# A change to a kernel

A Trainium2 kernel in raw Bass. Each change is traced through the code before it is run; then its result is given, and at the end why.

## The kernel

This version passes the check below. Parts that the changes do not touch are left out, as marked.

~~~python
import concourse.bass as bass
from concourse import mybir
from contextlib import ExitStack
F32 = mybir.dt.float32
F32R = mybir.dt.float32r
BF16 = mybir.dt.bfloat16
I32 = mybir.dt.int32
U32 = mybir.dt.uint32
ALU = mybir.AluOpType
ACT = mybir.ActivationFunctionType
AX = mybir.AxisListType.X
BANKS = 8
EPS = 1e-5
def flamingo_kernel(nc: bass.Bass, t, out: bass.AP):
    B, TOK, C = t["x"].shape
    SK = t["ctx_1024"].shape[1]
    INNER = t["L0_xattn_w_q"].shape[1]
    DH = 64
    H = INNER // DH
    CH = INNER // 128
    N = B * TOK
    HALF = N // 2
    HB = B // 2
    KHALF = HB * SK
    SCALE0 = float(DH) ** -0.5
    SCALE1 = float(C) ** -0.5
    E = t["L0_ffn_w1"].shape[0]
# ... lines 28 to 30 left out
    HC1 = HID1 // 128
    R1 = t["L1_ffn_Wr1"].shape[1]
    HG = 4
    GROUPS = H // HG
    STEPS = B * GROUPS
    TILES = 2 * HALF // 128 + E - 1
# ... lines 37 to 42 stand in the diff
    LT, LPV, LY = 3, 4, 7
    X0, X0N = "x", "x normed"
    schedule = []
# ... lines 46 to 71 stand in the diff
    unit_at = {unit: u for u, unit in enumerate(units)}
    chunks_of = {1: HC0, 3: HC1}
    def add_units(mine, between):
        rest = list(between)
# ... lines 76 to 120 left out
    def with_gaps(items, after):
        return [part for item in items for part in ([[item], []] if item[0] in after else [[item]])]
    rest = add_units(expert_units(1, 0)[n_tail:], one_by_one(
        [("stats", 1, 1), ("xhat", 1, 1), ("k1", 0), ("xT", 1, 1), ("logits", 1, 1), ("top", 1, 1), ("v1", 0),
         ("hot", 1, 1), ("weights", 1, 1), ("k1", 1), ("v1", 1), ("wT", 1, 1), ("b2", 1, 1)]))
    attend1 = {p: with_gaps(norm_items(2, p) + [("q1", p), ("s1", p), ("pT1", p), ("o1", p)], ("xhat", "s1"))
# ... lines 127 to 156 stand in the diff
    fill_at = {}
    fills_of_bank = [0] * BANKS
    def plan(key, bank):
        fill_at[key] = (bank, fills_of_bank[bank])
# ... lines 161 to 166 left out
    for item in schedule:
        if item[0] in FILLS and 0 <= step < STEPS + LY - 1:
# ... lines 169 to 171 left out
        elif item[0] in FILLS:
            plan(item, turn % 6)
            turn += 1
        elif item[0] in ("down", "dnt"):
# ... lines 176 to 188 left out
    with ExitStack() as ctx:
        def sb(name, shape, dt=F32):
            return ctx.enter_context(nc.sbuf_tensor(f"{name}_sb", shape, dt))
        def sem(name):
            return ctx.enter_context(nc.semaphore(name))
        bank = [ctx.enter_context(nc.psum_tensor(f"bank{i}", [128, 512], F32)) for i in range(BANKS)]
        bank_full = [sem(f"bank_full{i}") for i in range(BANKS)]
        bank_read = [sem(f"bank_read{i}") for i in range(BANKS)]
        def ps(key):
            return bank[fill_at[key][0]]
        def full(key):
            return bank_full[fill_at[key][0]]
        def read(key):
            return bank_read[fill_at[key][0]]
        def wait_full(eng, key):
            b, n = fill_at[key]
            eng.wait_ge(bank_full[b], n + 1)
        def wait_read(eng, key):
            b, n = fill_at[key]
            eng.wait_ge(bank_read[b], n + 1)
# ... lines 209 to 217 left out
        xhat = sb("xhat", [128, B, C])
        xnT = sb("xnT", [C, N])
# ... lines 220 to 229 left out
        b2_0 = sb("b2_0", [E, C])
        b2_1 = sb("b2_1", [E, C])
# ... lines 232 to 238 stand in the diff
        bv_row = sb("bv_row", [SK, C])
        bs2_row = sb("bs2_row", [128, C])
# ... lines 241 to 245 left out
        ident = sb("ident", [128, 128])
        iota_e = sb("iota_e", [128, E])
        minus_half = sb("minus_half", [128, B])
        stats = sb("stats", [128, B, 6])
# ... lines 250 to 252 left out
        logits = sb("logits", [128, B, E])
# ... lines 254 to 257 left out
        top = sb("top", [128, B, 8])
# ... lines 259 to 272 left out
        hot = sb("hot", [128, 2, B, E])
# ... lines 274 to 276 left out
        p0_ring = sb("p0", [128, 4, HG, SK])
        negmax = sb("negmax", [128, 2, HG])
        sum0 = sb("sum0", [128, 2, HG])
        recip0 = sb("recip0", [128, 2, HG])
        p0 = [p0_ring[:, (i + 2) % 4] for i in range(4)]
# ... lines 282 to 284 left out
        with ExitStack() as turn1:
            qT = sb1("qT", [128, CH, N])
# ... lines 287 to 290 left out
        tile_w1_0 = sb("tile_w1", [C, TILES, HID1])
        xs_0 = sb("xs_0", [128, TILES, C])
        be1 = sb("be1", [E, HID1])
        before_m = sb("before_m", [128, 128], BF16)
        ones_m = sb("ones_m", [128, 128], BF16)
# ... lines 296 to 304 stand in the diff
        slot_of = sb("slot_of", [128, HB, E])
# ... lines 306 to 311 stand in the diff
        tile_hot = sb("tile_hot", [E, TILES])
        bias_t = sb("bias_t", [128, 2, HC1, TILES])
        comb_w = sb("comb_w", [128, B, 2])
        hT = sb("hT", [128, 2, HC1, HALF])
# ... lines 316 to 319 left out
        pT1 = sb("pT1", [SK, B, 128])
# ... lines 321 to 331 left out
        xs_1 = w_kv[:, 0:TILES * C].rearrange("p (j c) -> p j c", c=C)
        x_rows = (xs_0[:], xs_1)
        y_of = [home.rearrange("p (k b c) -> p k b c", k=2, c=C)
                for home in (w_out[:].rearrange("p k c -> p (k c)"), w_q[:, :])]
# ... lines 336 to 342 stand in the diff
        split_turn = {0: 0, 1: 2, 3: 4}
        parts = {
# ... lines 345 to 351 left out
        for name in ("ctx_0", "ctx_1", "x", "w_v", "w_k", "w_q", "w_out", "cols", "w1", "w2", "we1", "we2", "wqkv1",
                     "router", "rows", "b_out", "gates", "be1", "xs_clear"):
            loaded[name] = sem(f"loaded_{name}")
        zeroed = sem("zeroed")
        ident_ready = sem("ident_ready")
        consts_ready = sem("consts_ready")
        exps0_ready = sem("exps0_ready")
        bias0_ready = sem("bias0_ready")
        recip_ready = sem("recip_ready")
        tanh_ready = sem("tanh_ready")
        dve_chain = sem("dve_chain")
        pool_chain = sem("pool_chain")
        var_ready = sem("var_ready")
        rstd_ready = sem("rstd_ready")
        xhat_ready = sem("xhat_ready")
        probs_ready = sem("probs_ready")
        probs1_ready = sem("probs1_ready")
        hi_ready = sem("hi_ready")
        lo_ready_dve = sem("lo_ready_dve")
        lo_ready_pool = sem("lo_ready_pool")
        x_split = sem("x_split")
        ctx_split = sem("ctx_split")
        x_ready = sem("x_ready")
        router_in = sem("router_in")
        router_exp = sem("router_exp")
        weights_ready = sem("weights_ready")
        stored = sem("stored")
        w1_landed = [sem(f"w1_landed{j}") for j in range(TILES)]
        xs_landed = [sem(f"xs_landed{g}") for g in range(TGROUPS)]
        ys_stored = [sem(f"ys_stored{p}") for p in range(2)]
# ... lines 382 to 392 stand in the diff
        def half_of(p):
            if isinstance(p, tuple):
                return slice(*p)
            return slice(HB * p, HB * (p + 1))
# ... lines 397 to 400 left out
        def wait_loaded(eng, name):
            eng.wait_ge(loaded[name], 16 * LOAD_COUNT.get(name, 1))
        row = lambda v: v.rearrange("(a n) -> a n", a=1)
        @block.sync
        def _(sp):
            def load(dst, src, name):
                sp.dma_start(dst, src).then_inc(loaded[name], 16)
# ... lines 408 to 413 left out
            sp.wait_ge(zeroed, 1)
# ... lines 415 to 419 left out
            load(col_rows[BK:BK + 1, :], row(t["L1_xattn_bk"]), "cols")
            load(col_rows[BR1:BR1 + 1, 0:R1], row(t["L1_ffn_br1"]), "cols")
            load(gates[:, 0:2], bcast_rows(t["g_xattn"], 128), "gates")
            load(gates[:, 2:4], bcast_rows(t["g_ffn"], 128), "gates")
            load(gates[:, 4:5], bcast_rows(t["L0_xattn_gate"], 128), "gates")
# ... lines 425 to 457 stand in the diff
                    wait_read(sp, ("dnt", p, js.stop - 1))
# ... lines 459 to 469 stand in the diff
                sp.wait_ge(x_ready, i + 1)
                sp.dma_start(out[i], x[:, i, :]).then_inc(stored, 16)
# ... lines 472 to 478 stand in the diff
                                    base=0, pattern=[[-1, 128]], channel_multiplier=1).then_inc(ident_ready, 1)
            nc.gpsimd.memset(minus_half[:], -0.5).then_inc(consts_ready, 1)
# ... lines 481 to 487 stand in the diff
                (bv_row[:], bcast_rows(t["L1_xattn_bv"], SK), "rows"),
                (bs2_row[:], bcast_rows(t["L1_ffn_bs2"], 128), "rows"),
# ... lines 490 to 501 left out
            for item in schedule:
# ... lines 503 to 513 left out
                elif item[0] == "attend" and 0 <= item[1] - 1 < STEPS:
                    j = item[1] - 1
                    pool.wait_ge(recip_ready, j + 1)
                    nc.gpsimd.tensor_tensor(p0[j % 4], p0[j % 4], recip0[:, j % 2, :].unsqueeze(2)
                                            .broadcast_to([128, HG, SK]), ALU.mult).then_inc(probs_ready, 1)
                    if 8 <= j < len(late) + 4:
                        load(*late[j - 4])
                elif item[0] == "consts":
# ... lines 522 to 526 left out
                    nc.gpsimd.affine_select(out=before_m[:], in_=ones_m[:], compare_op=ALU.is_gt, fill=0.0,
                                            base=0, pattern=[[1, 128]], channel_multiplier=-1) \
                        .then_inc(tables_ready, 1)
                    nc.gpsimd.affine_select(out=lower_e[:], in_=lowers[:], compare_op=ALU.is_gt, fill=0.0,
                                            base=0, pattern=[[1, E], [-1, E]], channel_multiplier=0) \
# ... lines 532 to 538 stand in the diff
                    _, p, i = item
                    if i == 0:
                        pool.wait_ge(slots_ready, p + 1)
                        pool.wait_ge(loaded["xs_clear"], 32)
                    for k in range(2):
                        pool.indirect_dma_start(
                            out=xs_hbm[p], out_offset=bass.IndirectOffsetOnAxis(
                                ap=slots[:, p, k, i:i + 1].bitcast(U32), axis=0),
# ... lines 547 to 559 stand in the diff
                    norms += 1
                    pool.wait_ge(var_ready, norms)
# ... lines 562 to 564 left out
        def _(act):
            def copy_out(key, dst, src):
                wait_full(act, key)
                nc.scalar.copy(dst, src).then_inc(read(key), 1)
            shifted = 0
            gates_done = False
            for item in schedule:
# ... lines 572 to 582 left out
                elif kind == "k0" and item[2] == 1:
                    if not gates_done:
                        gates_done = True
                        wait_loaded(act, "gates")
                        nc.scalar.activation(tanhs[:], gates[:], ACT.Tanh).then_inc(tanh_ready, 1)
# ... lines 588 to 594 stand in the diff
                    if 0 <= j < STEPS:
                        if j >= 4:
                            wait_full(act, ("o0", (j - 4) | 1))
                        copy_out(("pT0", j), pT0[j % 4],
                                 ps(("pT0", j))[0:SK, :].rearrange("p (h q) -> p h q", h=HG))
                    j = i - LPV
                    if 0 <= j < STEPS and j % 2:
                        b, half = j // GROUPS, (j % GROUPS) // 2
                        if b >= 2:
                            wait_full(act, ("y0", b - 2))
                        copy_out(("o0", j), oT[:, b % 2, half * CH // 2:(half + 1) * CH // 2, :],
# ... lines 606 to 612 stand in the diff
                        if i >= 4:
# ... lines 614 to 620 stand in the diff
                    shifted += 1
                    act.wait_ge(router_in, shifted)
                    nc.scalar.activation(probs[:, bs], logits[:, bs], ACT.Exp).then_inc(router_exp, 1)
                elif kind == "top" and item[1] == 3:
                    bs = half_of(item[2])
                    shifted += 1
                    act.wait_ge(router_in, shifted)
                    nc.scalar.activation(small[:, bs], small2[:, bs], ACT.Exp, scale=0.5).then_inc(router_exp, 1)
# ... lines 629 to 636 left out
                elif kind == "r1":
                    p = item[1]
                    wait_full(act, item)
                    nc.scalar.activation(r1T[:, HALF * p:HALF * (p + 1)], ps(item)[0:R1, :], ACT.Relu,
                                         bias=cols[0:R1, BR1:BR1 + 1]).then_inc(read(item), 1)
                elif kind == "up":
                    _, n, p, e, c = item
                    u = unit_at[(n, p, e)]
                    if u >= 2:
                        wait_full(act, ("down", *units[u - 2]))
# ... lines 647 to 651 left out
                    nc.scalar.activation(hT[:, u % 2, c, :], ps(item)[:, :], ACT.Relu if n == 1 else ACT.Silu,
                                         bias=cols[:, col:col + 1]).then_inc(read(item), 1)
                elif kind == "upt":
                    _, p, j = item
                    u = TILES * p + j
                    if u >= RING:
                        wait_full(act, ("dnt", (u - RING) // TILES, (u - RING) % TILES))
                    if j == 0:
                        wait_read(act, ("bias", p))
# ... lines 661 to 664 left out
                    last.then_inc(read(item), 1)
        @block.vector
        def _(dve):
            chain = [0]
            def link(ins):
                chain[0] += 1
                ins.then_inc(dve_chain, 1)
                dve.wait_ge(dve_chain, chain[0])
            def copy_out(key, dst, src):
                wait_full(dve, key)
                nc.vector.tensor_copy(dst, src).then_inc(read(key), 1)
# ... lines 676 to 681 stand in the diff
                    s = ps(key)[:, 0:HG * SK].rearrange("p (h k) -> p h k", h=HG)
# ... lines 683 to 693 stand in the diff
                                                .broadcast_to([128, HG, SK]), ALU.subtract).then_inc(read(key), 1)
                j = i - 1
# ... lines 696 to 705 left out
                if 0 <= j < STEPS and j % GROUPS == GROUPS - 1:
                    b = j // GROUPS
                    key = ("y0", b)
                    wait_full(dve, key)
                    nc.vector.scalar_tensor_tensor(out=x[:, b, :], in0=ps(key)[:, 0:C], scalar=gA[:, 0:1],
                                                   in1=x[:, b, :], op0=ALU.mult, op1=ALU.add) \
                        .then_inc(read(key), 1)
                    wait_read(dve, key)
# ... lines 714 to 718 left out
            for item in schedule:
# ... lines 720 to 735 left out
                elif kind == "cols":
                    copy_out(item, cols[:], ps(item)[:, 0:ROWS])
# ... lines 738 to 744 stand in the diff
                    bs = half_of(p)
                    for b in range(bs.start, bs.stop):
                        last = nc.vector.bn_stats(stats[:, b, :], src[:, b, :])
                    link(last)
# ... lines 749 to 751 left out
                    nc.vector.tensor_scalar(veps[:, bs], mv[:, bs, 1], EPS, None, ALU.add).then_inc(var_ready, 1)
                elif kind == "xhat":
# ... lines 754 to 760 left out
                    if n == X0:
                        link(last)
                    else:
                        last.then_inc(xhat_ready, 1)
                elif kind == "xT":
# ... lines 766 to 773 stand in the diff
                                                cols[:, BETA:BETA + 1], ALU.mult, ALU.add).then_inc(read(item), 1)
                    else:
                        nc.vector.tensor_copy(dst, ps(item)[:, :]).then_inc(read(item), 1)
# ... lines 777 to 780 left out
                elif kind == "xbias":
                    if item[1] == 0:
# ... lines 783 to 785 left out
                        bias, gate, bs = b_out_row, gA[:, 0:1], slice(0, B)
                    else:
                        wait_loaded(dve, "rows")
                        bias, gate, bs = bs2_row, tanhs[:, 3:4], half_of(item[2])
# ... lines 790 to 794 left out
                elif kind == "logits":
# ... lines 796 to 798 left out
                    bias = (gate_b_row if n == 1 else br2_row)[:].unsqueeze(1).broadcast_to([128, HB, E])
                    wait_full(dve, item)
                    nc.vector.tensor_tensor(logits[:, bs], lg, bias, ALU.add).then_inc(read(item), 1)
# ... lines 802 to 824 left out
                elif kind == "hot":
                    _, n, p = item
                    bs = half_of(p)
                    link(nc.vector.tensor_copy(top_atf[:, bs], top_at[:, bs]))
                    for k in range(2):
                        last = nc.vector.tensor_tensor(
                            hot[:, k, bs], top_atf[:, bs, k:k + 1].broadcast_to([128, HB, E]),
# ... lines 832 to 838 stand in the diff
                    _, n, p = item
                    bs = half_of(p)
# ... lines 841 to 849 left out
                    for k in range(2):
                        last = nc.vector.tensor_tensor(hotw[:, k], hot[:, k, bs],
                                                       tw[:, bs, k:k + 1].broadcast_to([128, HB, E]), ALU.mult)
                    link(last)
                    link(nc.vector.tensor_tensor(wts[:, bs], hotw[:, 0], hotw[:, 1], ALU.add))
                    nc.vector.tensor_scalar(wts[:, bs], wts[:, bs], gate, None, ALU.mult).then_inc(weights_ready, 1)
                    weight_sets += 1
# ... lines 857 to 893 stand in the diff
                elif kind == "gT":
                    _, p, g = item
                    js = group_tiles(g)
                    turn_g = TGROUPS * p + g
                    if turn_g >= 2:
                        q, h = divmod(turn_g - 2, TGROUPS)
                        wait_full(dve, ("upt", q, group_tiles(h).stop - 1))
# ... lines 901 to 904 left out
                elif kind == "comb":
                    p = item[1]
                    dve.wait_ge(gathered[p], 16 * 2 * HB)
# ... lines 908 to 920 left out
                elif kind == "b2":
                    xs = x[:, half_of(item[2]), :].rearrange("p b c -> p (b c)")
                    wait_full(dve, item)
                    nc.vector.tensor_tensor(xs, ps(item)[:, :], xs, ALU.add).then_inc(read(item), 1)
                    wait_read(dve, item)
                elif kind == "k1":
                    p = item[1]
                    wait_full(dve, item)
                    nc.vector.tensor_scalar(k1T[:, KHALF * p:KHALF * (p + 1)], ps(item)[:, 0:KHALF],
                                            cols[:, BK:BK + 1], None, ALU.add).then_inc(read(item), 1)
                elif kind == "v1":
                    wait_full(dve, item)
                    nc.vector.tensor_tensor(v1[:, half_of(item[1]), :],
                                            ps(item)[0:SK, :].rearrange("p (b c) -> p b c", c=C),
                                            bv_row[:].unsqueeze(1).broadcast_to([SK, HB, C]), ALU.add) \
                        .then_inc(read(item), 1)
                elif kind == "q1":
                    p = item[1]
                    wait_full(dve, item)
                    nc.vector.tensor_scalar(q1T[:, HALF * p:HALF * (p + 1)], ps(item)[:, :],
                                            cols[:, BQ:BQ + 1], None, ALU.add).then_inc(read(item), 1)
                elif kind == "s1":
# ... lines 943 to 946 left out
                    nc.vector.tensor_tensor(p1[:, bs, :], s, small[:, bs].unsqueeze(2)
                                            .broadcast_to([128, HB, SK]), ALU.subtract).then_inc(read(item), 1)
                elif kind == "o1":
# ... lines 950 to 959 left out
                    last.then_inc(read(item), 1)
# ... lines 961 to 971 left out
        def _(pe):
            def attend(i):
# ... lines 974 to 989 left out
                if 0 <= m < STEPS:
                    key = ("pT0", m)
# ... lines 992 to 995 left out
                    last.then_inc(full(key), 1)
                m = i - LPV
                if 0 <= m < STEPS and m % 2:
                    key = ("o0", m)
# ... lines 1000 to 1011 left out
                    last.then_inc(full(key), 1)
                m = i - LY
                if 0 <= m < STEPS and m % GROUPS == GROUPS - 1:
                    b = m // GROUPS
                    key = ("y0", b)
# ... lines 1017 to 1024 left out
                    last.then_inc(full(key), 1)
            seen = set()
            def first(name):
# ... lines 1028 to 1041 left out
            for item in schedule:
                kind = item[0]
                key = item
# ... lines 1045 to 1052 left out
                if kind == "ctxT":
                    first(f"ctx_{item[1]}")
                    for i in range(HB):
                        last = nc.tensor.transpose(dst[:, SK * i:SK * (i + 1)], ctx_tok[:, HB * item[1] + i, :],
# ... lines 1057 to 1063 stand in the diff
                    wait_read(pe, ("ctxT", b // HB))
                    if b < 2:
# ... lines 1066 to 1091 left out
                elif kind == "logits":
                    _, n, p = item
                    first("router")
                    wait_read(pe, ("xT", n, p) if n == 1 else ("r1", p))
# ... lines 1096 to 1106 left out
                elif kind == "b2":
                    _, n, p = item
                    wait_read(pe, ("wT", n, p))
# ... lines 1110 to 1124 left out
                elif kind == "q1":
                    p = item[1]
                    wait_read(pe, ("xT", 2, p))
                    last = nc.tensor.matmul(dst[:, :], wqkv1[:, 0, :], xnT[:, HALF * p:HALF * (p + 1)],
                                            start=True, stop=True)
                elif kind == "s1":
                    p = item[1]
                    wait_read(pe, ("q1", p))
# ... lines 1133 to 1143 left out
                elif kind == "o1":
                    p = item[1]
                    wait_read(pe, ("pT1", p))
# ... lines 1147 to 1151 left out
                elif kind == "r1":
                    p = item[1]
                    first("router")
                    wait_read(pe, ("xT", 3, p))
# ... lines 1156 to 1177 left out
                elif kind == "bias":
                    p = item[1]
                    first("be1")
                    pe.wait_ge(tile_hot_ready, p + 1)
                    for c in range(HC1):
                        last = nc.tensor.matmul(dst[:, TILES * c:TILES * (c + 1)], be1[:, 128 * c:128 * (c + 1)],
# ... lines 1184 to 1190 stand in the diff
                    _, p, j = item
                    wait_read(pe, ("gT", p, j // TG))
                    pe.wait_ge(w1_landed[j], 16 * (p + 1))
                    at = xsT[:, (TGROUPS * p + j // TG) % 2, 128 * (j % TG):128 * (j % TG + 1)]
# ... lines 1195 to 1197 left out
                elif kind == "dnt":
# ... lines 1199 to 1201 left out
                    if j == 0:
                        pe.wait_ge(tile_e_ready, p + 1)
# ... lines 1204 to 1210 left out
                elif kind == "down":
# ... lines 1212 to 1215 left out
                    for c in range(chunks):
                        wait_read(pe, ("up", n, p, e, c))
# ... lines 1218 to 1240 left out
~~~

## The check

Each version is built for the chip and then run in the instruction-level simulator with its race detector on. The run must end, and the outputs must be finite and agree with the reference within bounds. A version can fail by a data race, a semaphore race, a deadlock, NaN or inf, wrong values, a read of memory that it has not written, or a refusal by the build. The simulator fills memory that was never written with NaN and refuses most reads of bytes that still belong to an earlier tile.

## Change 1, to the kernel above

~~~diff
--- before.py
+++ after.py
@@ -37,6 +37,7 @@
     TG = 4
     TGROUPS = -(-TILES // TG)
     SLOTS = TILES * 128
+    PAGES = HALF // 128
     RING = 3
     def group_tiles(g):
         return range(TG * g, min(TG * (g + 1), TILES))
@@ -46,26 +47,22 @@
     def expert_units(n, p):
         return [(n, p, e) for e in range(E)] if n == 1 else [(n, p, E)]
     def route_items(n, p):
-        head = [("logits", n, p), ("top", n, p), ("hot", n, p), ("weights", n, p)]
-        if n == 3:
-            head += [("rank", p), ("w1tiles", p), *(("scatter", p, i) for i in range(HB)), ("bias", p)]
-        return head + [("wT", n, p), ("b2", n, p)]
-    def tile_items(p, between, lag=2):
-        rest = list(between)
-        for j in range(TILES + lag):
-            if j < TILES:
-                if j == 0:
+        return [("logits", n, p), ("top", n, p), ("hot", n, p), ("weights", n, p), ("wT", n, p), ("b2", n, p)]
+    def tile_items(between, lag=2):
+        tiles = [(p, j) for p in range(2) for j in range(TILES)]
+        schedule.append(("gT", 0, 0))
+        for u in range(len(tiles) + lag):
+            if u < len(tiles):
+                p, j = tiles[u]
+                if j == 0 and p:
                     schedule.append(("gT", p, 0))
                 if j % TG == TG - 2 and j // TG + 1 < TGROUPS:
                     schedule.append(("gT", p, j // TG + 1))
                 schedule.append(("upt", p, j))
-            if rest:
-                schedule.extend(rest.pop(0))
-            if j >= lag:
-                schedule.append(("dnt", p, j - lag))
-            if rest:
-                schedule.extend(rest.pop(0))
-        return rest
+            schedule.extend(between.get((u, 0), []))
+            if u >= lag:
+                schedule.append(("dnt", *tiles[u - lag]))
+            schedule.extend(between.get((u, 1), []))
     def norm_items(n, p):
         return [("stats", n, p), ("xhat", n, p), ("xT", n, p)]
     units = expert_units(1, 0) + expert_units(1, 1) + expert_units(3, 0) + expert_units(3, 1)
@@ -127,30 +124,28 @@
                for p in range(2)}
     into_ff1 = {p: with_gaps(norm_items(3, p) + [("xbias", 3, p), ("r1", p), ("logits", 3, p), ("top", 3, p)],
                              ("xhat",)) for p in range(2)}
-    dispatch = {p: [[("hot", 3, p), ("weights", 3, p), ("rank", p), ("w1tiles", p)],
-                    [("scatter", p, i) for i in range(HB)] + [("bias", p), ("wT", 3, p)], [("b2", 3, p)]]
-                for p in range(2)}
     chain = [[]] + attend1[0] + into_ff1[0]
     chain = [(rest[k] if k < len(rest) else []) + items for k, items in enumerate(chain)]
     chain[2] = [("split", "we1", 0)] + chain[2]
     chain[0] = [("consts",)] + chain[0]
     rest = add_units(expert_units(1, 1), chain)
-    shared = expert_units(3, 0)[0]
     for items in rest:
         schedule.extend(items)
-    schedule.extend(("up", *shared, c) for c in range(HC1))
-    schedule.append(("down", *units[unit_at[shared] - 1]))
-    chain = [[]] + attend1[1] + into_ff1[1] + dispatch[1]
-    schedule.extend(dispatch[0][0])
-    schedule.extend(chain.pop(0) + chain.pop(0))
-    schedule.append(("down", *shared))
-    schedule.extend(dispatch[0][1] + dispatch[0][2] + chain.pop(0))
-    rest = tile_items(0, [items for item in chain for items in (item, [])])
-    rest = tile_items(1, rest + [[]] * 6 + [[("gather", 0), ("comb", 0)]])
-    shared = expert_units(3, 1)[0]
+    first, second = expert_units(3, 0)[0], expert_units(3, 1)[0]
+    scatters = {p: [("scatter", p, i) for i in range(HB)] for p in range(2)}
+    schedule += [("hot", 3, 0), ("up", *first, 0), ("up", *first, 1), ("rank", 0), ("down", *units[unit_at[first] - 1]),
+                 ("up", *first, 2), ("up", *first, 3), ("scatter", 0, 0), ("stats", 2, 1), *scatters[0][1:],
+                 ("tiles", 0), ("xhat", 2, 1), ("weights", 3, 0), ("down", *first), ("xT", 2, 1), ("bias", 0),
+                 ("q1", 1), ("wT", 3, 0), ("s1", 1), ("b2", 3, 0), ("yslots", 0), ("pT1", 1), ("o1", 1)]
+    chain = into_ff1[1] + [[("hot", 3, 1), ("rank", 1)], [*scatters[1], ("tiles", 1)], [("weights", 3, 1)],
+                           [("bias", 1), ("wT", 3, 1)], [("b2", 3, 1), ("yslots", 1)]]
+    between = {(k // 2, k % 2): items for k, items in enumerate(chain)}
+    between[TILES + 6, 0] = [("gather", 0)]
+    between[TILES + 12, 0] = [("comb", 0)]
+    tile_items(between)
     schedule.append(("gather", 1))
-    schedule.extend(("up", *shared, c) for c in range(HC1))
-    schedule.append(("down", *shared))
+    schedule.extend(("up", *second, c) for c in range(HC1))
+    schedule.append(("down", *second))
     schedule.append(("comb", 1))
     def by_scalar(item):
         return item[0] == "v0" or item[2] == 1 or (item[0] == "q0" and item[1] % 2 == 1)
@@ -232,7 +227,8 @@
         ROW_B1, ROW_BS1 = 0, E * HC0
         ROW_G = ROW_BS1 + HC1
         ROWS = ROW_G + 5
-        col_rows = sb("col_rows", [ROWS, 128])
+        col_rows_all = sb("col_rows", [128, 128])
+        col_rows, zero_rows = col_rows_all[0:ROWS], col_rows_all[64:128]
         cols = sb("cols", [128, ROWS])
         GAMMA, BETA, BQ, BK, BR1 = range(ROW_G, ROW_G + 5)
         b_out_row = sb("b_out_row", [128, C])
@@ -296,9 +292,9 @@
         lower_e = sb("lower_e", [128, E, E])
         iota_j = sb("iota_j", [128, TILES])
         iota_p = sb("iota_p", [128, 1])
-        filled = sb("filled", [128, TG])
+        filled = sb("filled", [128, PAGES])
         sel = sb("sel", [128, HB + 1, E], BF16)
-        more = sb("more", [128, E, TG])
+        more = sb("more", [128, E, PAGES])
         tiles_of = sb("tiles_of", [128, E])
         lowers = sb("lowers", [128, E, E])
         start_of = sb("start_of", [128, E])
@@ -306,6 +302,11 @@
         slot_k = sb("slot_k", [128, 2, HB, E])
         slot_f = sb("slot_f", [128, 2, HB])
         slots = sb("slots", [128, 2, 2, HB], I32)
+        y_slots = sb("y_slots", [128, 2, 2, HB], I32)
+        y_slot_of = sb("y_slot_of", [128, HB, E])
+        skipped = sb("skipped", [128, E])
+        page_of = sb("page_of", [128, 2, TILES], I32)
+        page_f = sb("page_f", [128, TILES])
         past = sb("past", [128, TILES, E])
         tile_ef = sb("tile_ef", [128, TILES])
         tile_e = sb("tile_e", [128, 2, TILES], I32)
@@ -336,7 +337,7 @@
         xsT = pT0_all[:].rearrange("p r h q -> p r (h q)")
         hT_t = p0_ring[:].rearrange("p r h k -> p (r h k)")[:, 0:RING * HC1 * 128] \
             .rearrange("p (r c q) -> p r c q", r=RING, q=128)
-        xs_hbm = [nc.dram_tensor(f"xs_hbm{p}", (SLOTS, C), F32).ap() for p in range(2)]
+        xs_hbm = [nc.dram_tensor(f"xs_hbm{p}", (E * HALF, C), F32).ap() for p in range(2)]
         ys_hbm = [nc.dram_tensor(f"ys_hbm{p}", (SLOTS, C), F32).ap() for p in range(2)]
         pT0_in_w_q = w_q[0:SK, :].rearrange("p (r h q) -> p r h q", r=2, q=128)
         pT0 = [pT0_own[:, 0], pT0_own[:, 1], pT0_in_w_q[:, 0], pT0_in_w_q[:, 1]]
@@ -382,11 +383,12 @@
         scattered = [sem(f"scattered{p}") for p in range(2)]
         gathered = [sem(f"gathered{p}") for p in range(2)]
         tables_ready = sem("tables_ready")
-        xs_zero = sem("xs_zero")
         sel_ready = sem("sel_ready")
         tile_e_ready = sem("tile_e_ready")
+        tile_e_map = sem("tile_e_map")
         tile_hot_ready = sem("tile_hot_ready")
         slots_ready = sem("slots_ready")
+        y_slots_ready = sem("y_slots_ready")
         def split_cols(name, i):
             width = HID0 if name == "w1" else 512
             return slice(width * i, width * (i + 1))
@@ -425,33 +427,40 @@
             load(b_out_row[:], bcast_rows(t["L0_xattn_b_out"], 128), "b_out")
             load(w_out[:], t["L0_xattn_w_out"].rearrange("(k p) c -> p k c", p=128), "w_out")
             load(w1[:], t["L0_ffn_w1"].rearrange("e c h -> c e h"), "w1")
-            sp.wait_ge(xs_zero, 1)
-            for p in range(2):
-                load(xs_hbm[p].rearrange("(j s) c -> s j c", s=128),
-                     xnT[:, 0:C].unsqueeze(1).broadcast_to([128, TILES, C]), "xs_clear")
             load(w2[:], t["L0_ffn_w2"].rearrange("e (k p) c -> p e k c", p=128), "w2")
             load(we2[:, 0:E], t["L1_ffn_We2"].rearrange("e (k p) c -> p e k c", p=128), "we2")
             load(we2[:, E], t["L1_ffn_Ws2"].rearrange("(k p) c -> p k c", p=128), "we2")
+            for p in range(2):
+                load(xs_hbm[p].rearrange("(j s) c -> s j c", s=64),
+                     zero_rows.unsqueeze(1).broadcast_to([64, E * HALF // 64, C]), "xs_clear")
             wait_full(sp, ("s0", STEPS - 1))
             wait_full(sp, ("o0", STEPS - 1))
             load(we1[:, 0, :], t["L1_ffn_Ws1"], "we1")
             load(be1[:], t["L1_ffn_be1"], "be1")
-            def load_w1_tiles(p):
-                sp.wait_ge(tile_e_ready, p + 1)
-                for j in range(TILES):
+            def load_w1(p, js):
+                for j in js:
                     e = sp.value_load(tile_e[0:1, p, j:j + 1], min_val=0, max_val=E - 1)
                     if p:
                         sp.wait_ge(w1_landed[j], 16)
                     sp.dma_start(w1_tile(p, j), t["L1_ffn_We1"][bass.ds(e, 1), :, :].rearrange("a c h -> (a c) h")) \
                         .then_inc(w1_landed[j], 16)
-            def load_xs(p):
+            def load_xs(p, g):
+                pages = xs_hbm[p].rearrange("(j s) c -> j s c", s=128)
+                for j in group_tiles(g):
+                    page = sp.value_load(page_of[0:1, p, j:j + 1], min_val=0, max_val=E * PAGES - 1)
+                    sp.dma_start(x_rows[p][:, j, :], pages[bass.ds(page, 1), :, :].rearrange("a s c -> (a s) c")) \
+                        .then_inc(xs_landed[g], 16)
+            def load_tiles(p):
+                sp.wait_ge(tile_e_ready, p + 1)
+                load_w1(p, range(0, 6))
                 sp.wait_ge(scattered[p], 16 * 2 * HB)
-                for g in range(TGROUPS):
-                    js = group_tiles(g)
-                    if p:
-                        sp.wait_ge(xs_landed[g], 16)
-                    sp.dma_start(x_rows[p][:, js.start:js.stop, :], xs_hbm[p][128 * js.start:128 * js.stop, :]
-                                 .rearrange("(j s) c -> s j c", s=128)).then_inc(xs_landed[g], 16)
+                if p:
+                    for g in range(TGROUPS):
+                        sp.wait_ge(xs_landed[g], 16 * len(group_tiles(g)))
+                load_xs(p, 0)
+                for g in range(1, TGROUPS):
+                    load_w1(p, range(3 * g + 3, 3 * g + 6))
+                    load_xs(p, g)
             def store_ys(p):
                 for g in range(TGROUPS):
                     js = group_tiles(g)
@@ -459,11 +468,9 @@
                     wait_read(sp, ("dnt", p, js.stop - 2))
                     sp.dma_start(ys_hbm[p][128 * js.start:128 * js.stop, :].rearrange("(j s) c -> s j c", s=128),
                                  x_rows[p][:, js.start:js.stop, :]).then_inc(ys_stored[p], 16)
-            load_w1_tiles(0)
-            load_xs(0)
+            load_tiles(0)
             wait_read(sp, ("down", 1, 1, E - 1))
-            load_w1_tiles(1)
-            load_xs(1)
+            load_tiles(1)
             store_ys(0)
             store_ys(1)
             for i in range(B):
@@ -472,7 +479,7 @@
             sp.wait_ge(stored, 16 * B)
         @block.gpsimd
         def _(pool):
-            nc.gpsimd.memset(col_rows[:], 0.0).then_inc(zeroed, 1)
+            nc.gpsimd.memset(col_rows_all[:], 0.0).then_inc(zeroed, 1)
             nc.gpsimd.memset(ident[:], 0.0).then_inc(pool_chain, 1)
             pool.wait_ge(pool_chain, 1)
             nc.gpsimd.affine_select(out=ident[:], in_=ident[:], compare_op=ALU.not_equal, fill=1.0,
@@ -481,7 +488,6 @@
             for e in range(E):
                 nc.gpsimd.memset(iota_e[:, e:e + 1], float(e)).then_inc(consts_ready, 1)
             pool.wait_ge(consts_ready, E + 1)
-            nc.gpsimd.memset(xnT[:, 0:C], 0.0).then_inc(xs_zero, 1)
             def load(dst, src, name):
                 pool.dma_start(dst, src).then_inc(loaded[name], 16)
             late = [
@@ -532,7 +538,7 @@
                         .then_inc(tables_ready, 1)
                     for j in range(TILES):
                         nc.gpsimd.memset(iota_j[:, j:j + 1], float(j)).then_inc(tables_ready, 1)
-                    for m in range(TG):
+                    for m in range(PAGES):
                         nc.gpsimd.memset(filled[:, m:m + 1], 128.0 * m).then_inc(tables_ready, 1)
                     nc.gpsimd.memset(sel[:, HB, :], 0.0).then_inc(tables_ready, 1)
                 elif item[0] == "scatter":
@@ -547,13 +553,14 @@
                             in_=xhat[:, HB * p + i, :], in_offset=None).then_inc(scattered[p], 16)
                 elif item[0] == "gather":
                     p = item[1]
+                    pool.wait_ge(y_slots_ready, p + 1)
                     pool.wait_ge(ys_stored[p], 16 * TGROUPS)
                     for i in range(HB):
                         for k in range(2):
                             pool.indirect_dma_start(
                                 out=y_of[p][:, k, i, :], out_offset=None, in_=ys_hbm[p],
                                 in_offset=bass.IndirectOffsetOnAxis(
-                                    ap=slots[:, p, k, i:i + 1].bitcast(U32), axis=0)).then_inc(gathered[p], 16)
+                                    ap=y_slots[:, p, k, i:i + 1].bitcast(U32), axis=0)).then_inc(gathered[p], 16)
                 elif item[0] == "stats":
                     p = item[2]
                     bs = half_of(p)
@@ -588,7 +595,8 @@
                     copy_out(item, kT[:, item[1], KHALF:2 * KHALF], ps(item)[:, 0:KHALF])
                 elif kind == "q0" and by_scalar(item):
                     _, c, p = item
-                    copy_out(item, qT[:, c, HALF * p:HALF * (p + 1)], ps(item)[:, :])
+                    wait_full(act, item)
+                    nc.scalar.mul(qT[:, c, HALF * p:HALF * (p + 1)], ps(item)[:, :], SCALE0).then_inc(read(item), 1)
                 elif kind == "attend":
                     i = item[1]
                     j = i - LT
@@ -606,7 +614,7 @@
                                  ps(("o0", j))[:, :].rearrange("p (c q) -> p c q", q=128))
                     if i < STEPS and i % 2 == 0:
                         wait_read(act, ("s0", i))
-                        nc.scalar.activation(p0[i % 4], p0[i % 4], ACT.Exp, scale=SCALE0) \
+                        nc.scalar.activation(p0[i % 4], p0[i % 4], ACT.Exp) \
                             .then_inc(exps0_ready, 1)
                     elif i < STEPS:
                         act.wait_ge(bias0_ready, i // 2 + 1)
@@ -614,7 +622,7 @@
                             wait_full(act, ("pT0", i - 4))
                         for h in range(HG):
                             last = nc.scalar.activation(p0[i % 4][:, h, :], ps(("s0", i))[:, SK * h:SK * (h + 1)],
-                                                        ACT.Exp, bias=negmax[:, 1, h:h + 1], scale=SCALE0)
+                                                        ACT.Exp, bias=negmax[:, 1, h:h + 1])
                         last.then_inc(read(("s0", i)), 1)
                 elif kind == "logits":
                     bs = half_of(item[2])
@@ -676,6 +684,12 @@
             def split_two(raw, hi, lo, signal):
                 link(nc.vector.tensor_copy(hi, raw))
                 nc.vector.tensor_tensor(lo, raw, hi.bitcast(F32), ALU.subtract).then_inc(signal, 1)
+            def pick_slots(p, of, dst, signal):
+                for k in range(2):
+                    last = nc.vector.tensor_tensor(slot_k[:, k], hot[:, k, half_of(p)], of[:], ALU.mult)
+                link(last)
+                link(nc.vector.tensor_reduce(slot_f[:], slot_k[:], AX, ALU.add))
+                nc.vector.tensor_copy(dst, slot_f[:]).then_inc(signal, 1)
             def attend(i):
                 if i < STEPS:
                     key = ("s0", i)
@@ -683,11 +697,10 @@
                     wait_full(dve, key)
                     if i % 2 and i >= 2:
                         wait_read(dve, ("s0", i - 2))
-                    link(nc.vector.tensor_reduce(negmax[:, i % 2, :], s, AX, ALU.max))
                     if i % 2:
-                        nc.vector.tensor_scalar(negmax[:, 1, :], negmax[:, 1, :], -SCALE0, None, ALU.mult) \
-                            .then_inc(bias0_ready, 1)
+                        nc.vector.tensor_reduce(negmax[:, 1, :], s, AX, ALU.max, negate=True).then_inc(bias0_ready, 1)
                     else:
+                        link(nc.vector.tensor_reduce(negmax[:, 0, :], s, AX, ALU.max))
                         if i >= 4:
                             wait_full(dve, ("pT0", i - 4))
                         nc.vector.tensor_tensor(p0[i % 4], s, negmax[:, 0, :].unsqueeze(2)
@@ -738,7 +751,9 @@
                 elif kind == "k0" and item[2] == 0:
                     copy_out(item, kT[:, item[1], 0:KHALF], ps(item)[:, 0:KHALF])
                 elif kind == "q0" and not by_scalar(item):
-                    copy_out(item, qT[:, item[1], 0:HALF], ps(item)[:, :])
+                    wait_full(dve, item)
+                    nc.vector.tensor_scalar(qT[:, item[1], 0:HALF], ps(item)[:, :], SCALE0, None, ALU.mult) \
+                        .then_inc(read(item), 1)
                 elif kind == "stats":
                     _, n, p = item
                     src = xhat if n == X0N else x
@@ -766,8 +781,6 @@
                     _, n, p = item
                     dst = xnT[:, HALF * p:HALF * (p + 1)]
                     wait_full(dve, item)
-                    if (n, p) == (0, 0):
-                        wait_loaded(dve, "xs_clear")
                     if n == 0:
                         wait_read(dve, ("cols",))
                         nc.vector.tensor_scalar(dst, ps(item)[:, :], cols[:, GAMMA:GAMMA + 1],
@@ -832,7 +845,7 @@
                             iota_e[:].unsqueeze(1).broadcast_to([128, HB, E]), ALU.is_equal)
                     link(last)
                     if n == 3:
-                        dve.wait_ge(tables_ready, 2 + TILES + TG + 1)
+                        dve.wait_ge(tables_ready, 2 + TILES + PAGES + 1)
                         nc.vector.tensor_tensor(sel[:, 0:HB, :], hot[:, 0, bs], hot[:, 1, bs], ALU.add) \
                             .then_inc(sel_ready, 1)
                 elif kind == "weights":
@@ -857,37 +870,47 @@
                     dve.wait_ge(weights_ready, weight_sets)
                 elif kind == "rank":
                     p = item[1]
-                    bs = half_of(p)
-                    ranks = ps(item)[:, 0:HB * E].rearrange("p (b e) -> p b e", e=E)
-                    totals = ps(item)[:, HB * E:(HB + 1) * E]
                     wait_full(dve, item)
-                    link(nc.vector.tensor_tensor(more[:], totals.unsqueeze(2).broadcast_to([128, E, TG]),
-                                                 filled[:].unsqueeze(1).broadcast_to([128, E, TG]), ALU.is_gt))
+                    link(nc.vector.scalar_tensor_tensor(
+                        out=slot_of[:], in0=iota_e[:].unsqueeze(1).broadcast_to([128, HB, E]), scalar=float(HALF),
+                        in1=ps(item)[:, 0:HB * E].rearrange("p (b e) -> p b e", e=E), op0=ALU.mult, op1=ALU.add))
+                    pick_slots(p, slot_of, slots[:, p], slots_ready)
+                elif kind == "tiles":
+                    p = item[1]
+                    key = ("rank", p)
+                    ranks = ps(key)[:, 0:HB * E].rearrange("p (b e) -> p b e", e=E)
+                    totals = ps(key)[:, HB * E:(HB + 1) * E]
+                    link(nc.vector.tensor_tensor(more[:], totals.unsqueeze(2).broadcast_to([128, E, PAGES]),
+                                                 filled[:].unsqueeze(1).broadcast_to([128, E, PAGES]), ALU.is_gt))
                     link(nc.vector.tensor_reduce(tiles_of[:], more[:], AX, ALU.add))
                     link(nc.vector.tensor_tensor(lowers[:], tiles_of[:].unsqueeze(1).broadcast_to([128, E, E]),
                                                  lower_e[:], ALU.mult))
                     link(nc.vector.tensor_reduce(start_of[:], lowers[:], AX, ALU.add))
                     nc.vector.scalar_tensor_tensor(
-                        out=slot_of[:], in0=start_of[:].unsqueeze(1).broadcast_to([128, HB, E]), scalar=128.0,
-                        in1=ranks, op0=ALU.mult, op1=ALU.add).then_inc(read(item), 1)
+                        out=y_slot_of[:], in0=start_of[:].unsqueeze(1).broadcast_to([128, HB, E]), scalar=128.0,
+                        in1=ranks, op0=ALU.mult, op1=ALU.add).then_inc(read(key), 1)
                     link(nc.vector.tensor_tensor(
                         past[:, :, 1:E], start_of[:, 1:E].unsqueeze(1).broadcast_to([128, TILES, E - 1]),
                         iota_j[:].unsqueeze(2).broadcast_to([128, TILES, E - 1]), ALU.is_le))
                     link(nc.vector.tensor_reduce(tile_ef[:], past[:, :, 1:E], AX, ALU.add))
-                    nc.vector.tensor_copy(tile_e[:, p, :], tile_ef[:]).then_inc(tile_e_ready, 1)
-                    wait_read(dve, item)
-                    for k in range(2):
-                        last = nc.vector.tensor_tensor(slot_k[:, k], hot[:, k, bs], slot_of[:], ALU.mult)
-                    link(last)
-                    for k in range(2):
-                        last = nc.vector.tensor_reduce(slot_f[:, k], slot_k[:, k], AX, ALU.add)
-                    link(last)
-                    nc.vector.tensor_copy(slots[:, p], slot_f[:]).then_inc(slots_ready, 1)
+                    nc.vector.tensor_copy(tile_e[:, p, :], tile_ef[:]).then_inc(tile_e_map, 1)
+                    link(nc.vector.tensor_scalar(skipped[:], tiles_of[:], -1.0, float(PAGES), ALU.mult, ALU.add))
+                    link(nc.vector.tensor_tensor(
+                        past[:, :, 1:E], past[:, :, 1:E],
+                        skipped[:, 0:E - 1].unsqueeze(1).broadcast_to([128, TILES, E - 1]), ALU.mult))
+                    link(nc.vector.tensor_reduce(page_f[:], past[:, :, 1:E], AX, ALU.add))
+                    link(nc.vector.tensor_tensor(page_f[:], page_f[:], iota_j[:], ALU.add))
+                    dve.wait_ge(tile_e_map, p + 1)
+                    nc.vector.tensor_scalar(page_of[:, p, :], page_f[:], float(E * PAGES - 1), None, ALU.min) \
+                        .then_inc(tile_e_ready, 1)
                     if p == 0:
                         link(nc.vector.tensor_tensor(lowers[:, 0, :], ident[:, 0:E], iota_e[:], ALU.mult))
                         link(nc.vector.tensor_reduce(iota_p[:], lowers[:, 0, :], AX, ALU.add))
                     nc.vector.tensor_scalar(tile_hot[:], tile_ef[0:E, :], iota_p[0:E, 0:1], None, ALU.is_equal) \
                         .then_inc(tile_hot_ready, 1)
+                    wait_read(dve, key)
+                elif kind == "yslots":
+                    pick_slots(item[1], y_slot_of, y_slots[:, item[1]], y_slots_ready)
                 elif kind == "bias":
                     p = item[1]
                     copy_out(item, bias_t[:, p].rearrange("p c j -> p (c j)"), ps(item)[:, 0:HC1 * TILES])
@@ -1057,7 +1080,7 @@
                                                    ident[0:SK, 0:SK])
                 elif kind == "cols":
                     first("cols")
-                    last = nc.tensor.transpose(dst[:, 0:ROWS], col_rows[:], ident[0:ROWS, 0:ROWS])
+                    last = nc.tensor.transpose(dst[:, 0:ROWS], col_rows, ident[0:ROWS, 0:ROWS])
                 elif kind == "v0":
                     _, b, p = item
                     first("w_v")
@@ -1184,7 +1207,7 @@
                                                 tile_hot[:], start=True, stop=True)
                 elif kind == "gT":
                     _, p, g = item
-                    pe.wait_ge(xs_landed[g], 16 * (p + 1))
+                    pe.wait_ge(xs_landed[g], 16 * len(group_tiles(g)) * (p + 1))
                     for i, j in enumerate(group_tiles(g)):
                         last = nc.tensor.transpose(dst[:, 128 * i:128 * (i + 1)], x_rows[p][:, j, :], ident[:])
                 elif kind == "upt":
~~~

### Trace

1. Hunks in order.
 - PAGES = HALF//128 is added.
 - `route_items` loses its n == 3 branch. `tile_items` now runs both halves as one list.
 - The late schedule is rebuilt around `rank`, a new `tiles` and a new `yslots`.
 - `col_rows_all` [128,128] replaces `col_rows`; `zero_rows` is partitions 64..127.
 - `filled` and `more` use PAGES. New buffers: `y_slots`, `y_slot_of`, `skipped`, `page_of`, `page_f`.
 - `xs_hbm` grows to E*HALF rows. `xs_zero` goes; `tile_e_map` and `y_slots_ready` come.
 - SP: the clear uses `zero_rows`, and tiles load one page per DMA. `xs_landed` counts 16 per tile.
 - Pool: wider memset, `filled` loop, and gather by `y_slots`.
 - ACT and DVE: SCALE0 moves into `q0`, and the odd max uses `negate=True`.
 - DVE: `pick_slots`, split `rank`, and the `xs_clear` wait is removed from `xT`. PE: new `xs_landed` threshold.

2. Sizes. `ps(item)[:, :]` of 512 columns fills `xnT[:, HALF*p:...]`, so HALF = 512 and PAGES = 4 = TG. `xs[...]` takes HB*C = 512 columns; an `xhat` row goes through a 128-wide transpose, so C = 128, HB = 4, B = 8. `load_w1` covers 0..5, then 6..8, 9..11, 12..14. That is 15 tiles if E = 8 (8 + 7), with TGROUPS = 4 and groups of 4, 4, 4, 3. The `max8`-sized `top` fits E = 8. The value of E itself is an input's shape and is not printed, but the ranges close on 15.

3. Clear. Who writes `zero_rows`? `memset(col_rows_all[:], 0.0).then_inc(zeroed, 1)`, and SP passes `wait_ge(zeroed, 1)` before the loads. Could a row load overwrite it? Rows end at ROWS = E*HC0+HC1+5, and the passing `bias_t` fits HC1*TILES in a bank. HC0 is left out, so ROWS <= 64 cannot be fully proved; with HC1 = 4 (the `up` items 0..3) and HC0 = 4 it is 41. The destination view has s = 64 and j = 64, matching the source [64,64,128]. Two DMAs give 32, which Pool awaits before its first scatter.

4. Does removing the `xs_clear` wait from `xT` expose `xnT`? The DMA no longer reads `xnT`, and the Pool memset of it is gone as well. Nothing is left to order.

5. Scale. Scores are q·k with q already times SCALE0, by `nc.scalar.mul` or `tensor_scalar`, and both Exp forms drop the scale. Even steps subtract +max. Odd steps add `negmax` = -max from the negated reduce, which signals `bias0_ready` itself. The write to `negmax[:, 1]` follows `wait_read(dve, ("s0", i - 2))`, so the older ACT reader is done. PSUM is read by DVE and then ACT, ordered by `bias0_ready`.

6. `rank`. slot = 512*e + rank, at most 4095, inside 4096 rows. `scalar_tensor_tensor` has one PSUM input. `pick_slots` links the multiplications and the reduce before the copy; the linked wait covers each SBUF read-after-write the Trainium skill warns of (VectorE page). `hot` of half 0 is not rewritten by half 1, so `yslots` may read it later.

7. Bank held from `rank` to `tiles`. Can PE refill it too early, or block for ever? `read(key)` is incremented only in `tiles`, by the last PSUM reader (`totals` was read before it by a linked op). Refill is every sixth fill. Between ("rank",0) and ("tiles",0) stand ("up",2), ("up",3) and one `down` with separate planning: two fills. For p = 1, the neighbouring half-slots hold one `upt` or `dnt`, possibly a `gT`. DVE reaches `tiles` without needing a sixth fill, so no cycle forms.

8. Page arithmetic. With tiles_of = [3,0,2,...], start_of = [0,3,3,5,...]. Tile 0: past is all 0, e = 0, page 0. Tile 3: start[1], start[2] <= 3, e = 2, skipped 1+4 = 5, page 8 = 4*2+0. That is right. Last tile 14: e = 7, page 28+14-start, clipped to 31; an excess tile reads written data and no y slot names it. y slot = 128*start+rank lies below 15*128. In-place `past` and `page_f` steps cover identical elements and are linked.

9. `tile_e` now signals `tile_e_map`. Do SP and PE still see it written? DVE waits `tile_e_map >= p+1` before the `page_of` instruction that raises `tile_e_ready`; the order carries through. `tile_hot` for p = 1 overwrites what PE's bias 0 read; DVE passed the full wait of bias 0 earlier.

10. Semaphores on loads. For p = 0, group 0 gets 4 increments of 16 and PE waits 64; group 3 waits 48. SP waits the same totals before any p = 1 load, and PE then waits 128 or 96. Each is a whole total, with no later increments able to fill it, which the shared-semaphore warning of the Trainium skill (DMA page) requires. `w1_landed[j]` is held to 16 before the second load.

11. Schedule. `stats(2,1)` follows `down(1,1,E-1)`. Pool meets `scatter(0,0)` (slots_ready 1 from `rank`), then `stats(2,1)`, and DVE raises `var_ready` before `xhat`. `xT(2,1)` writes half 1 of `xnT` after the `logits(1,1)` reads. In the tile list, the chain has 8 + 5 = 13 entries and ends at u = 6, so `bias(1)` precedes `upt(1,0)` at u = 15. `upt` u waits `dnt` u-3, issued at iteration u-1. `gT(1,0)` is turn 4 and waits `upt(0,11)`, already issued.

12. SP deadlock? `load_tiles(1)` needs `tile_e_ready` 2 and `scattered[1]` = 128, from items before u = 6, which need only half-0 tiles already loadable. Then `store_ys(0)` feeds `gather 0` at u = 21; `comb 0` is at 27. Pool has only `gather 1` after that. At the join, `gT(1,0)` waits for loads that never wait on a `dnt` placed after it. `y_slots_ready` reaches 1 and 2 before both gathers.

13. Scatter sources: `xhat` half 0 is final after n = 3; `xhat(2,1)` writes half 1 only. `scatters[1]` follows `xhat(3,1)`. DRAM reads follow `scattered`, itself after the clear.

14. Build. The new SBUF is a few hundred bytes per partition, placed before `hT`, which only moves up by as much. SP's `value_load` calls rise from 30 to 60; how registers are handed out is not shown, so this is a residual risk. `negate=True` is likewise an unseen builder argument, and neither supports a finding.

15. Weighing. No fault follows from the printed lines. The riskiest access is the second PSUM read of `rank` in `tiles`, closed by `.then_inc(read(key), 1)` on its last reader with only a few fills between. The page loads are closed by the `16 * len(group_tiles(g))` waits. The forecast is that the version passes, with the remaining doubt mainly on registers and on ROWS.

Verdict before the run: it passes the check (chance of passing: 80 in 100).

### Result

The version passed the check. It also gave the right result on a Trainium2 chip.

## Why change 1 passed

A near version failed with a semaphore race:

~~~text
SemaphoreRace: PE (I-4596) waits for semaphore $174 xs_landed0 >= 16, which can be met by SP (I-180) (incremented it to 16) and also by SP (I-222) (incremented it to 64): on hardware the wait may pass after either.
~~~

From that version to this one:

~~~diff
--- before.py
+++ after.py
@@ -1208,5 +1208,5 @@
                 elif kind == "gT":
                     _, p, g = item
-                    pe.wait_ge(xs_landed[g], 16 * (p + 1))
+                    pe.wait_ge(xs_landed[g], 16 * len(group_tiles(g)) * (p + 1))
                     for i, j in enumerate(group_tiles(g)):
                         last = nc.tensor.transpose(dst[:, 128 * i:128 * (i + 1)], x_rows[p][:, j, :], ident[:])
~~~

The easiest place to break was the `xs_landed[g]` count. The old `load_xs` issued one DMA per group. The new one issues one per tile, `for j in group_tiles(g)`, and each adds 16 to the same semaphore. Group 0 therefore reaches 64 and group 3, with three tiles, 48.

The line that holds it is `pe.wait_ge(xs_landed[g], 16 * len(group_tiles(g)) * (p + 1))`. PE waits for 64 or 48 in half 0 and for 128 or 96 in half 1. SP passes `sp.wait_ge(xs_landed[g], 16 * len(group_tiles(g)))` before it issues half 1's page loads, so no later increment can fill half 0's count.

The near version kept `16 * (p + 1)`. Its message names the wait `xs_landed0 >= 16`, met by I-180, which brought the count to 16, and also by I-222, which brought it to 64. These are likely the first and last page loads of group 0. The transposes read all four tiles, so that wait did not cover them.

The rule is in the message and in the Trainium skill's DMA page: two DMAs in flight on one semaphore can fill each other's count, and only the full total shows that the data has landed.

The trace in hindsight. The forecast was right. Step 10 decided it: 64 and 48, then 128 and 96, are whole totals. Its words "before any p = 1 load" are false: `load_w1(p, range(0, 6))` issues six weight loads for half 1 before SP waits on `xs_landed`; all the page loads come after. The conclusion on `xs_landed` stands. Steps 3 and 7 leaned on left-out lines, the value of HC0 and the members of `FILLS`. The pass settles the doubts of step 14: the build accepted the 60 `value_load` calls and `negate=True`. The separate chip run gave the right result.

To carry over. When one DMA per group becomes one per tile on the same semaphore, recount every wait on it, the consumer's and the issuer's, against the full total, including a shorter last group and the second pass.
